# A change to a kernel

A Trainium2 kernel in raw Bass. Each change is traced through the code before it is run; then its result is given, and at the end why.

## The inputs

The reference program's inputs, by name, type and shape:

~~~text
x: float32 [4, 1024, 1024]
fside_BxSxS_0: float32 [4, 1024, 1024]
cond_512: float32 [4, 256]
L0_cond_w: float32 [1024]
L0_cond_u: float32 [1024]
L0_ffn_weight: float32 [1024, 1024]
L0_ffn_bias: float32 [1024]
~~~

## The kernel

This version passes the check below. Parts that the changes do not touch are left out, as marked.

~~~python
from contextlib import ExitStack
import concourse.bass as bass
from concourse import mybir
from concourse.alu_op_type import AluOpType as ALU
P = 128
F32 = mybir.dt.float32
F16 = mybir.dt.float16
BF16 = mybir.dt.bfloat16
ACT = mybir.ActivationFunctionType
AX = mybir.AxisListType
E30 = 10686474581524.463
CAP = 30.0
DEN_MIN = 1e-8
LN_BIAS = 2.0 ** -60
S_MIN = 2.0 ** -40
HI_SCALE = 2.0 ** -2
LO_GAIN = 2.0 ** 7
SIGN = 1.0
TINY = 2.0 ** -126
TINY_GAIN = 2.0 ** 24
SEED = 2
def bi_wkv_binary_ffn(nc, x, k, cond, w, u, weight, bias, out):
    B, T, C = x.shape
    CT = C // P
    TT = T // P
    H = 512
    NH = T // H
    TH = H // P
    N = B * CT
    LAG = CT + 1
    TD = cond.shape[1]
    LAST = N - CT
    NO = 4
    SOON = N - 6
    NX = 3
    NV = 3
    PLAIN = range(TT // 2, TT)
    assert T == C and NH == 2 and CT == 8 and N == 32
    MORE = {9: 0, 10: 2, 11: 5, 12: 7, 13: 9, 17: 19, 18: 21, 19: 23, 20: 26, 21: 28, 22: 30, 23: 32}
    def made(n):
        return 0 if n < LAG else MORE.get(n, 2 * (n - LAG + 1))
    def cleared(n):
        if n < LAG:
            return 0
        return made(n) if made(n) == made(n - 1) else made(n) - 1
    copied = {u - 1: n for n in range(LAST - 1) for u in range(cleared(n - 1), cleared(n))}
    STORED = {11: 23, 12: 24, 13: 24, 14: 25, 15: 25, 16: 26, 17: 26, 18: 27, 19: 28, 20: 28, 21: 29, 22: 29, 23: 30}
# ... lines 48 to 54 left out
    def summed(n):
        return [m for m in range(LAST) if added[m] == n]
    def hurried(n):
        return 2 <= n < LAST and n % 3 == 1
    def split(n):
        return hurried(n) or 2 <= n <= CT
    def ends(n):
        return range(2 * (n // 3 - 1), 2 * (n // 3)) if n % 3 == 0 and 3 <= n <= LAG else range(0)
    def put_off(n):
        return 0 < n < CT and n % 3 == 0
    def tile_of(a, n):
        return a.rearrange("b (q p) (c f) -> b c p q f", p=P, f=P)[n // CT, n % CT]
    with ExitStack() as ctx:
        def sb(name, shape, dt=F32):
            return ctx.enter_context(nc.sbuf_tensor(name, shape, dt))
        def ps(name, shape, dt=F32):
            return ctx.enter_context(nc.psum_tensor(name, shape, dt))
        def sem(name):
            return ctx.enter_context(nc.semaphore(name))
        k_nat = [sb(f"k_nat{p}", [P, TT, P]) for p in range(2)]
        x_nat = [sb(f"x_nat{p}", [P, TT, P]) for p in range(NX)]
        terms = sb("terms", [P, 2 + NV, T])
# ... lines 77 to 90 left out
        junk = o_nat[2][:, :, :].rearrange("p q f -> p (q f)")
        park = [acts[:, 0, 2 * q:2 * q + 2, :].rearrange("p i t -> p (i t)").bitcast(F32) for q in range(TH)]
        parks = acts[:, 0, 0:CT, :].rearrange("p i t -> p (i t)").bitcast(F32).rearrange("p (q c) -> p q c", q=TH)
        ident = sb("ident", [P, P])
        rows = x_end[0:3 * CT, 0, 0:P]
        wub = sb("wub", [P, 3 * CT])
        cond4 = x_end[0:B, 1, 0:TD]
        csum = sb("csum", [B, 1])
        ecs = sb("ecs", [P, B])
        tf1 = sb("tf1", [P, B])
# ... lines 101 to 104 left out
        eew = sb("eew", [P, CT])
        dec = sb("dec", [P, N])
        onem = sb("onem", [P, N])
        scl = sb("scl", [P, N])
# ... lines 109 to 120 left out
        sT = ps("sT", [P, T])
        prod = ps("prod", [P, NH, H])
        yT = ps("yT", [P, TH, P])
        cols = ps("cols", [P, H])
        cols_ps = cols[:, 0:2 * N].rearrange("p (a n) -> p a n", a=2)
        dec_ps, back_ps = cols_ps[:, 0, :], cols_ps[:, 1, :]
        wT = prod[:, :, :].rearrange("p h (c f) -> p (h c) f", f=P)
        x_turned = prod[:, :, :].rearrange("p h f -> p (h f)")
        wub_ps = yT[:, :, :].rearrange("p q f -> p (q f)")[:, 0:3 * CT]
        csum_ps = prod[:, 1, 0:B]
        s_par, s_cond, s_id, s_rows, s_wub, s_csum, s_every, s_ew, s_eew, s_ecs, s_const, s_ucol, s_dve, s_osc, s_gain, s_decays, s_iscl = (
            sem(a) for a in ("s_par", "s_cond", "s_id", "s_rows", "s_wub", "s_csum", "s_every", "s_ew", "s_eew", "s_ecs",
                             "s_const", "s_ucol", "s_dve", "s_osc", "s_gain", "s_decays", "s_iscl"))
        k_in, w_in, num_in = ([sem(f"{a}{p}") for p in range(2)] for a in ("k_in", "w_in", "num_in"))
        x_in = [sem(f"x_in{p}") for p in range(NX)]
        k_first = [sem(f"k_first{i}") for i in range(NH)]
        s_head, s_scl, s_lscl, s_capped = (sem(a) for a in ("s_head", "s_scl", "s_lscl", "s_capped"))
        o_out = [sem(f"o_out{p}") for p in range(NO)]
# ... lines 139 to 142 left out
        s_tail, s_plain = sem("s_tail"), sem("s_plain")
        num_last = [sem(f"num_last{i}") for i in range(NH)]
        s_soon = [sem(f"s_soon{i}") for i in range(N - SOON)]
        st = {a: sem("d_" + a) for a in (
            "kT", "below", "expE", "expU", "sig", "sT", "clamp", "val", "own", "Fd", "Fn", "starts", "yd", "yn", "den",
            "ln", "rec", "chk", "two", "inv", "gate", "base", "hi", "hib", "lo",
            "prod", "ev", "yT", "yc", "abs", "sgn", "wT", "xT", "rawT", "orow", "orow_sb", "early", "early_ev", "early_yT", "early_sb", "soon", "nat", "joined", "scaled",
            "last_half", "last_yn", "prior_up", "prior_down", "res", "prior_hi", "prior_hib", "prior_lo", "last_den", "last_ln", "last_rec", "last_chk", "last_inv", "last_gate",
            "last_base", "last_hi", "last_hib", "last_lo")}
        def seed(eng, *steps):
            for a in steps:
                eng.sem_inc(st[a], SEED)
        def done(eng, a, n):
            eng.wait_ge(st[a], n + 1 + SEED)
        def k_landed(eng, n):
            eng.wait_ge(k_in[n % 2], (n - 1 if n % 2 else n - 2) * 8 + 16)
        def landed(eng, sems, n, p):
            eng.wait_ge(sems[p], (n - p) * 8 + 16)
        def x_landed(eng, n):
            eng.wait_ge(x_in[n % NX], n // NX * 16 + 16)
        def flags(n):
            return dict(wt=int(n < CT), nxt=int(n + 1 < N), nxt3=int(n + 3 < N),
                        mid=int(1 <= n), low=int(2 <= n), late=int(LAG <= n))
        def run(step):
            for n in range(N):
                step(n, n % 2, **flags(n))
        yT_flat = yT[:, :, :].rearrange("p q f -> p (q f)")
        bank = [kT[:, 0:H], kT[:, H:T], prod[:, 0, :], yT_flat, prod[:, 1, :], cols[:, :], sT[:, H:T], sT[:, 0:H]]
        park_bank = 2 * [prod[:, 0, :], prod[:, 1, :], sT[:, 0:H], sT[:, H:T]]
        LATE = [9, 8, 11, 10, 13, 12, 15]
        tails = [bank[TT - 2][:, 0:H // 2], bank[3][:, 0:H // 2]]
        def made_in(u):
            if u == 4 * CT:
                return yT_flat
            return sT[:, u % 2 * H:(u % 2 + 1) * H] if u > 4 * CT and u // 2 % 2 else prod[:, u % 2, :]
        def parked(i):
            return CT - 4 + i // TH
        def time_half(i):
            return slice(H, T) if i == 0 else slice(0, H)
        def x_of(n):
            return x_end[:, n - SOON, :].rearrange("p (q f) -> p q f", q=TT) if n >= SOON else x_nat[n % NX][:, :, :]
        def x_flat(n):
            return x_end[:, n - SOON, :] if n >= SOON else x_nat[n % NX][:, :, :].rearrange("p q f -> p (q f)")
        def o_tail(j):
            if 3 <= j < TT - 2:
                return x_end[:, j - 3, :]
            if j == TT - 1:
                return x_end[:, 3, :]
            a = x_nat[(j + 2) % NX] if j < 3 else k_nat[0]
            return a[:, :, :].rearrange("p q f -> p (q f)")
        def rows_of(j):
            q = (j + TT // 2) % TT
            return slice(q * P, (q + 1) * P)
        def natural(a, j):
            return a[B - 1, rows_of(j), :]
        block = ctx.enter_context(nc.Block())
        @block.sync
        def _(sp):
            for i, a in enumerate((w, u, bias)):
                sp.dma_start(x_end[i * CT:(i + 1) * CT, 0, 0:P], a.rearrange("(c p) -> c p", p=P)).then_inc(s_par, 16)
            sp.dma_start(cond4, cond).then_inc(s_cond, 16)
            sp.wait_ge(s_par, 48)
            sp.wait_ge(s_cond, 16)
            sp.dma_start(k_nat[1][:, :, :], tile_of(k, 1)).then_inc(k_in[1], 16)
            def load_x(n):
                sp.dma_start(x_nat[n % NX][:, :, :], tile_of(x, n)).then_inc(x_in[n % NX], 16)
            def load_tail(j):
                sp.wait_ge(b_in[j], 16)
                sp.dma_start(o_tail(j), natural(out, j)).then_inc(t_in[j], 16)
            def fill(b, q):
                t = slice(q * P, (q + 1) * P)
                sp.dma_start(out[b, t, :], x[b, t, :]).then_inc(x_out[b], 16)
            def fill_last(j):
                sp.dma_start(natural(out, j), natural(x, j)).then_inc(t_out[j], 16)
            load_x(0)
            load_x(1)
            def step(n, p, wt, nxt, nxt3, mid, low, late):
                if wt:
                    done(sp, "wT", n - 2)
                    done(sp, "abs", n - 2)
                    sp.dma_start(w_nat[p][:, :], weight.rearrange("(o p) i -> o p i", p=P)[n])\
                      .then_inc(w_in[p], 16)
                if n == 0:
                    load_x(2)
                if mid and n + 2 < SOON:
                    done(sp, "sT", n - 1)
                    load_x(n + 2)
                if nxt3:
                    done(sp, "kT", n + 1)
                    sp.dma_start(k_nat[1 - p][:, :, :], tile_of(k, n + 3)).then_inc(k_in[1 - p], 16)
                if 1 <= n < 7:
                    sp.dma_start(x_of(SOON + n - 1), tile_of(x, SOON + n - 1)).then_inc(s_soon[n - 1], 16)
                if n == N - 3:
                    done(sp, "gate", SOON + 1)
                    load_tail(4)
                if n == N - 2:
                    done(sp, "gate", SOON + 2)
                    load_tail(5)
                    done(sp, "kT", N - 2)
                    load_tail(6)
                if n == N - 1:
                    done(sp, "gate", SOON + 3)
                    load_tail(7)
                if 1 <= n <= 3 * TT:
                    fill((n - 1) // TT, (n - 1) % TT)
                if 1 <= n <= TT:
                    fill_last(n - 1)
            run(step)
            for j in PLAIN[:-1]:
                done(sp, "res", 2 * j + 1)
                sp.dma_start(natural(out, j), o_tail(j)).then_inc(s_plain, 16)
            for i, (lo, hi) in enumerate(((H, C), (0, H // 2), (H // 2, H))):
                done(sp, "res", 2 * TT - 2 + i)
                sp.dma_start(natural(out, TT - 1)[:, lo:hi], o_tail(TT - 1)[:, lo:hi]).then_inc(s_plain, 16)
            sp.wait_ge(s_plain, 16 * len(PLAIN) + 32)
            for p in range(NO):
                sp.wait_ge(o_out[p], 16 * len(range(p, LAST, NO)))
            sp.wait_ge(s_tail, 16 * (TT - len(PLAIN)))
        @block.gpsimd
        def _(pool):
            seed(pool, "chk", "inv", "base", "lo")
            pool.memset(ident[:, :], 1.0).then_inc(s_id, 1)
            pool.wait_ge(s_id, 1)
            pool.affine_select(out=ident[:, :], in_=ident[:, :], compare_op=ALU.is_equal, fill=0.0, base=0,
                               pattern=[[-1, P]], channel_multiplier=1).then_inc(s_id, 1)
            pool.wait_ge(s_dve, 2)
            pool.tensor_scalar(gain[:, :], tf[:, :], 0.2 / HI_SCALE / (C * SIGN), 0.8 / HI_SCALE / (C * SIGN),
                               ALU.mult, ALU.add).then_inc(s_gain, 1)
# ... lines 271 to 277 left out
            def low_half(n, p):
                done(pool, "hib", n)
                pool.tensor_tensor(acts[:, 1, n % (2 * CT), :], wkv[p][:, :], rec[p][:, :], ALU.subtract)\
                    .then_inc(st["lo"], 1)
            def low_part(n, p, t):
                done(pool, "hib", n)
                return pool.tensor_tensor(acts[:, 1, n % (2 * CT), t], wkv[p][:, t], rec[p][:, t], ALU.subtract)
            def biases(j):
                pool.wait_ge(t_out[j], 16)
                pool.dma_start(natural(out, j), bias.unsqueeze(0).to_broadcast([P, C]), accum_op=ALU.add)\
                    .then_inc(b_in[j], 16)
            def store(m):
                done(pool, "yc", 2 * m + 1)
                pool.wait_ge(x_out[m // CT], 16 * TT)
                pool.dma_start(tile_of(out, m), o_nat[m % NO][:, :, :], accum_op=ALU.add)\
                    .then_inc(o_out[m % NO], 16)
            def last_num(i):
                t = time_half(i)
                pool.dma_start(ekv[(N - 1) % NV][:, t], own[1][:, t], accum_op=ALU.add).then_inc(num_last[i], 16)
            def base(n):
                done(pool, "gate", n)
                landed(pool, num_in, n, n % 2)
                pool.tensor_tensor(wkv[n % 2][:, :], wkv[n % 2][:, :], ekv[n % NV], ALU.mult).then_inc(st["base"], 1)
            def step(n, p, wt, nxt, nxt3, mid, low, late):
                W, R = wkv[1 - p][:, :], rec[1 - p][:, :]
                ready = summed(n)
                if low:
                    base(n - 2)
                if n <= LAST:
                    for m in ready[0:1]:
                        store(m)
                    ready = ready[1:]
                if 3 <= n < TT + 3:
                    biases(n - 3)
                if mid:
                    done(pool, "rec", n - 1)
                    done(pool, "lo", n - 3)
                    pool.tensor_tensor(W, euk[1 - p][:, :], R, ALU.mult).then_inc(st["chk"], 1)
                if split(n):
                    low_part(n - 2, p, slice(0, H))
                elif low:
                    low_half(n - 2, p)
                if mid:
                    done(pool, "two", n - 1)
                    pool.tensor_tensor(W, W, R, ALU.mult).then_inc(st["inv"], 1)
                if n == N - 1:
                    pool.wait_ge(st["last_yn"], 1)
                    last_num(0)
                    done(pool, "gate", n - 1)
                    landed(pool, num_in, n - 1, 1 - p)
                    pool.tensor_tensor(W[:, H:T], W[:, H:T], ekv[(n - 1) % NV][:, H:T], ALU.mult)\
                        .then_inc(st["prior_up"], 1)
                    pool.wait_ge(st["last_yn"], 2)
                    last_num(1)
                    return
                done(pool, "yn", n)
                pool.dma_start(ekv[n % NV], own[p][:, :], accum_op=ALU.add).then_inc(num_in[p], 16)
                if split(n):
                    done(pool, "den", n)
                    low_part(n - 2, p, slice(H, T)).then_inc(st["lo"], 1)
                for m in ready:
                    store(m)
            run(step)
            def join(j):
                pool.wait_ge(t_in[j], 16)
                pool.tensor_tensor(o_tail(j), o_tail(j), park[j - PLAIN[0]], ALU.add).then_inc(st["joined"], 1)
            def add_tail(j):
                done(pool, "res", 2 * j + 1)
                pool.wait_ge(b_in[j], 16)
                pool.dma_start(natural(out, j), o_tail(j), accum_op=ALU.add).then_inc(s_tail, 16)
# ... lines 348 to 358 left out
        def _(pe):
            seed(pe, "kT", "sT", "prod", "yT", "wT")
            def turn(dst, src, what, one):
                for q in range(src):
                    ins = pe.transpose(dst(q), what(q), one)
                return ins
            def k_turn(n, p):
                k_landed(pe, n)
                done(pe, "own", n - 1)
                turn(lambda q: kT[:, q * P:(q + 1) * P], TT, lambda q: k_nat[p][:, q, :],
                     ident[:, :]).then_inc(st["kT"], 1)
            def x_turn(i):
                pe.wait_ge(s_soon[i], 16)
                pe.wait_ge(st["soon"], i)
                turn(lambda q: x_turned[:, q * P:(q + 1) * P], TT, lambda q: x_of(SOON + i)[:, q, :],
                     ident[:, :]).then_inc(st["xT"], 1)
            def s_turn(n):
                done(pe, "sig", n if n < LAST - 1 else SOON - 1)
                done(pe, "gate", n - 1)
                turn(lambda q: sT[:, q * P:(q + 1) * P], TT, lambda q: x_of(n)[:, q, :],
                     ident[:, :]).then_inc(st["sT"], 1)
            def raw_turn(n):
                x_landed(pe, n)
                done(pe, "gate", LAST - 2)
                done(pe, "sig", n - 1)
                turn(lambda q: sT[:, q * P:(q + 1) * P], TT, lambda q: x_of(n)[:, q, :],
                     ident[:, :]).then_inc(st["rawT"], 1)
            def product(u, tiles):
                m, h = u // 2, u % 2
                for c in tiles:
                    for part, view in enumerate((sgn[:, :, :], sgn[:, :, :].bitcast(BF16))):
                        ins = pe.matmul(made_in(u), view[:, c, m % CT * P:m % CT * P + P],
                                        acts[:, part, m // CT % 2 * CT + c, h * H:(h + 1) * H],
                                        start=(part == 0 and c == 0), stop=(part == 1 and c == CT - 1))
                return ins
            def part(u, lo, hi):
                done(pe, "lo", u // (2 * CT) * CT + hi - 1)
                product(u, range(lo, hi))
            def rest(u):
                done(pe, "lo", u // (2 * CT) * CT + CT - 1)
                product(u, range(CT - 1, CT)).then_inc(st["prod"], 1)
            def unit(u):
                done(pe, "lo", u // (2 * CT) * CT + CT - 1)
                done(pe, "ev", u - 2 if u < 4 * CT else u - 4)
                product(u, range(CT)).then_inc(st["prod"], 1)
            def turned(u):
                if 0 <= u < 2 * LAST:
                    done(pe, "ev", u)
                    done(pe, "yc", u - 1)
                    turn(lambda q: yT[:, q, :], TH,
                         lambda q: y_fm[u // 2 % 2][:, u % 2 * H + q * P:u % 2 * H + (q + 1) * P],
                         ident[:, :]).then_inc(st["yT"], 1)
            def begun(i, lo, hi):
                done(pe, "lo", LAST + hi - 1)
                for c in range(lo, hi):
                    for part, view in enumerate((sgn[:, :, :], sgn[:, :, :].bitcast(BF16))):
                        ins = pe.matmul(park_bank[i], view[:, c, i * P:i * P + P],
                                        acts[:, part, LAST // CT % 2 * CT + c, 0:H],
                                        start=(part == 0 and c == 0), stop=(part == 1 and c == parked(i) - 1))
                if hi == parked(i):
                    ins.then_inc(st["early"], 1)
            def early_turn(i):
                pe.wait_ge(st["early_ev"], i + 1)
                done(pe, "yc", 47)
                pe.wait_ge(st["early_sb"], i)
                turn(lambda q: yT[:, q, :], TH,
                     lambda q: y_fm[i // 2 % 2][:, i % 2 * H + q * P:i % 2 * H + (q + 1) * P],
                     ident[:, :]).then_inc(st["early_yT"], 1)
            def across(v, dst, tiles, begin, end):
                for c in tiles:
                    for part, view in enumerate((sgn[:, :, :], sgn[:, :, :].bitcast(BF16))):
                        ins = pe.matmul(dst, acts[:, part, LAST // CT % 2 * CT + c, rows_of(v // 2)],
                                        view[:, c, v % 2 * H:(v % 2 + 1) * H],
                                        start=(begin and part == 0 and c == tiles[0]),
                                        stop=(end and part == 1 and c == tiles[-1]))
                return ins
            pe.wait_ge(s_id, 2)
            pe.wait_ge(s_par, 48)
            pe.transpose(wub_ps, rows, ident[0:3 * CT, 0:3 * CT]).then_inc(s_rows, 1)
            pe.wait_ge(s_csum, 1)
            pe.matmul(csum_ps, csum[:, 0:1].to_broadcast([B, P]), ident[0:B, 0:B], start=True, stop=True)\
              .then_inc(s_every, 1)
            for i in range(NH):
                pe.wait_ge(k_first[i], 16)
                for q in range(i * TH, (i + 1) * TH):
                    ins = pe.transpose(kT[:, q * P:(q + 1) * P], k_nat[0][:, q, :], ident[:, :])
                ins.then_inc(s_head if i == 0 else st["kT"], 1)
            def step(n, p, wt, nxt, nxt3, mid, low, late):
                if n == LAST:
                    raw_turn(LAST)
                    turned(4 * CT - 1)
                    k_turn(n + 1, 1 - p)
                    part(4 * CT + 1, 0, CT - 2)
                    raw_turn(LAST + 1)
                    done(pe, "ev", 4 * CT - 2)
                    part(4 * CT + 4, 0, CT - 2)
                    s_turn(LAST - 1)
                    done(pe, "yc", 4 * CT - 1)
                    part(4 * CT, 0, CT - 2)
                    for u in (4 * CT + 1, 4 * CT + 4, 4 * CT):
                        part(u, CT - 2, CT - 1)
                if n == LAST + 1:
                    done(pe, "gate", LAST - 1)
                    part(4 * CT + 2, 0, CT - 1)
                    k_turn(n + 1, 1 - p)
                    part(4 * CT + 3, 0, CT - 1)
                    rest(4 * CT)
                    rest(4 * CT + 1)
                    rest(4 * CT + 2)
                    turned(4 * CT)
                    rest(4 * CT + 3)
                    rest(4 * CT + 4)
                    turned(4 * CT + 1)
                    unit(4 * CT + 5)
                if n == LAST + 2:
                    turned(34)
                    unit(38)
                    k_turn(n + 1, 1 - p)
                    turned(35)
                    unit(39)
                    turned(36)
                    unit(40)
                    turned(37)
                if n == LAST + 3:
                    unit(41)
                    k_turn(n + 1, 1 - p)
                    turned(38)
                    unit(42)
                    turned(39)
                    unit(43)
                    turned(40)
                    unit(44)
                if n == LAST + 4:
                    turned(41)
                    k_turn(n + 1, 1 - p)
                    unit(45)
                    turned(42)
                    unit(46)
                    turned(43)
                    unit(47)
                    turned(44)
                if n == LAST + 5:
                    begun(0, 0, 3)
                    k_turn(n + 1, 1 - p)
                    turned(45)
                    begun(1, 0, 3)
# ... lines 505 to 559 left out
                if wt:
# ... lines 561 to 564 left out
                    turn(lambda c: wT[:, c, :], CT, lambda c: w_nat[p][:, c * P:(c + 1) * P],
                         ident[:, :]).then_inc(st["wT"], 1)
                if not wt and not late:
                    done(pe, "sgn", CT - 1)
                    pe.wait_ge(s_osc, 1)
                    turn(lambda c: prod[:, c // TH, c % TH * P:(c % TH + 1) * P], CT,
                         lambda c: oscale[:, LAST + c:LAST + c + 1].to_broadcast([P, P]),
                         ident[:, :]).then_inc(st["orow"], 1)
                    pe.wait_ge(st["orow_sb"], 1)
            run(step)
            def opened(v, hi):
                across(v, bank[v], range(hi), True, False)
            def sixth(*results):
                done(pe, "lo", N - 3)
                for v in results:
                    across(v, bank[v], range(CT - 3, CT - 2), False, False)
            pe.wait_ge(st["early_ev"], 5)
            opened(2, CT - 3)
            early_turn(4)
            pe.wait_ge(st["early_ev"], 6)
            opened(4, CT - 3)
            pe.wait_ge(st["early_ev"], 7)
            opened(7, CT - 3)
            early_turn(5)
            pe.wait_ge(st["early_ev"], 8)
            opened(6, CT - 3)
            done(pe, "own", N - 1)
            opened(0, CT - 3)
            early_turn(6)
            opened(1, CT - 3)
            early_turn(7)
            sixth(0, 1, 2, 4, 6, 7)
            pe.wait_ge(st["early_sb"], CT)
            opened(3, CT - 2)
            pe.wait_ge(st["last_yn"], 2)
            opened(5, CT - 2)
            def ended(v, lo):
                across(v, bank[v % TT], range(lo, CT), v >= TT, True).then_inc(st["nat"], 1)
            pe.wait_ge(st["prior_lo"], 1)
            for v in range(TT // 2):
                across(v, bank[v], range(CT - 2, CT - 1), False, False)
            pe.wait_ge(st["last_lo"], 1)
            for v in range(TT // 2):
                ended(v, CT - 1)
            for v in range(TT // 2, TT):
                ended(v, CT - 2)
            pe.wait_ge(st["prior_lo"], 2)
            pe.wait_ge(st["last_lo"], 2)
            for v in LATE:
                done(pe, "res", v - TT)
                ended(v, parked(v % 2 * TH))
            for f, tail in enumerate(tails):
                done(pe, "res", TT + LATE.index(TT + 3))
                for c in range(parked(0), CT):
                    for part, view in enumerate((sgn[:, :, :], sgn[:, :, :].bitcast(BF16))):
                        ins = pe.matmul(tail, acts[:, part, LAST // CT % 2 * CT + c, rows_of(TT - 1)],
                                        view[:, c, f * H // 2:(f + 1) * H // 2],
                                        start=(c == parked(0) and part == 0), stop=(c == CT - 1 and part == 1))
                ins.then_inc(st["nat"], 1)
        @block.scalar
        def _(act):
            seed(act, "below", "expE", "expU", "sig", "ln", "rec", "two", "hi", "hib", "ev", "yc", "abs", "sgn")
            for i in range(NH):
                act.dma_start(k_nat[0][:, i * TH:(i + 1) * TH, :], tile_of(k, 0)[:, i * TH:(i + 1) * TH, :])\
                   .then_inc(k_first[i], 16)
            act.preload_act_table_set("natural_log_exp_and_others")
            act.wait_ge(s_wub, 1)
            act.activation(ew[:, :], wub[:, 0:CT], ACT.Exp).then_inc(s_ew, 1)
            act.wait_ge(s_ew, 1)
            act.activation(eew[:, :], ew[:, :], ACT.Exp, scale=-1.0).then_inc(s_eew, 1)
            act.wait_ge(s_every, 1)
            act.activation(ecs[:, :], csum_ps, ACT.Exp, scale=-1.0).then_inc(s_ecs, 1)
            def below(n, p):
                done(act, "kT", n)
                done(act, "den", n - 2)
                act.activation(ek[p], kT[:, :], ACT.Relu, scale=-1.0, bias=cap[:, 0:1]).then_inc(st["below"], 1)
            def exp_e(n, p):
                act.wait_ge(s_capped, 1)
                done(act, "below", n - 1)
                act.activation(ek[p], ek[p], ACT.Exp, scale=-1.0, bias=capped[:, n:n + 1]).then_inc(st["expE"], 1)
            def exp_u(n, p):
                act.activation(euk[p][:, :], kT[:, :], ACT.Exp, bias=ucol[:, n:n + 1]).then_inc(st["expU"], 1)
            def evac(u):
                m, h = u // 2, u % 2
                act.wait_ge(s_osc, 1)
                done(act, "prod", u)
                if u >= 4:
                    done(act, "yT", u - 4)
                act.activation(y_fm[m % 2][:, h * H:(h + 1) * H], made_in(u), ACT.Identity,
                               scale=oscale[:, m:m + 1], bias=bcol[:, m:m + 1]).then_inc(st["ev"], 1)
            def pair(u):
                m = u // 2
                done(act, "prod", u + 1)
                done(act, "yT", u - 3)
                act.activation(y_fm[m % 2][:, :], sT[:, :] if m % 2 else x_turned, ACT.Identity,
                               scale=oscale[:, m:m + 1], bias=bcol[:, m:m + 1]).then_inc(st["ev"], 2)
            def y_copy(u):
                m, h = u // 2, u % 2
                if h == 0 and m >= NO:
                    act.wait_ge(o_out[m % NO], m // NO * 16)
                done(act, "yT", u)
                act.copy(o_nat[m % NO][:, h * TH:(h + 1) * TH, :], yT[:, :, :]).then_inc(st["yc"], 1)
            def clear(lo, hi):
                for u in range(lo, hi):
                    evac(u)
                    if u >= 1:
                        y_copy(u - 1)
            def inverse(n, p):
                done(act, "den", n)
                done(act, "lo", n - 2)
                act.activation(rec[p][:, :], euk[p][:, :], ACT.Ln, bias=lnb[:, 0:1]).then_inc(st["ln"], 1)
                done(act, "ln", n)
                act.activation(rec[p][:, :], rec[p][:, :], ACT.Exp, scale=-1.0).then_inc(st["rec"], 1)
            def halves(n, p):
                if n >= 2 * CT:
                    done(act, "prod", n // CT * 2 * CT - 2 * CT - 1)
                high = acts[:, 0, n % (2 * CT), :]
                act.mul(high, wkv[p][:, :], 1.0 / LO_GAIN).then_inc(st["hi"], 1)
                done(act, "hi", n)
                act.mul(rec[p][:, :], high, LO_GAIN).then_inc(st["hib"], 1)
            def sums(n, p):
                landed(act, w_in, n, p)
                done(act, "abs", n - 1)
                act.activation(junk, w_nat[p][:, :], ACT.Abs, accum_out=asum[:, n:n + 1])\
                   .then_inc(st["abs"], 1)
            def signs(n):
                done(act, "wT", n)
                act.activation(sgn[:, :, n * P:(n + 1) * P], wT, ACT.Sign, scale=TINY_GAIN, bias=tiny[:, 0:1])\
                   .then_inc(st["sgn"], 1)
            def end_gate(i):
                act.wait_ge(st["xT"], i + 1)
                act.activation(x_end[:, i, :], x_turned, ACT.Sigmoid).then_inc(st["soon"], 1)
            def raw_gate(n):
                act.wait_ge(st["rawT"], n - LAST + 1)
                act.activation(x_flat(n), sT[:, :], ACT.Sigmoid).then_inc(st["sig"], 1)
            def early_evac(i):
                act.wait_ge(st["early"], i + 1)
                if i >= 4:
                    act.wait_ge(st["early_yT"], i - 3)
                else:
                    done(act, "yT", 44 + i)
                act.activation(y_fm[i // 2 % 2][:, i % 2 * H:(i % 2 + 1) * H], park_bank[i], ACT.Identity,
                               scale=oscale[:, LAST + i:LAST + i + 1]).then_inc(st["early_ev"], 1)
            def early_copy(i):
                act.wait_ge(st["early_yT"], i + 1)
                act.copy(parks[:, :, i * P:(i + 1) * P], yT[:, :, :]).then_inc(st["early_sb"], 1)
            act.wait_ge(s_dve, 4)
            act.copy(dec_ps, dec[:, :]).then_inc(s_decays, 1)
            act.wait_ge(s_const, 3)
            act.wait_ge(s_ucol, 2)
            act.wait_ge(s_head, 1)
            act.activation(ek[0][:, 0:H], kT[:, 0:H], ACT.Exp)
            done(act, "kT", 0)
            act.activation(ek[0][:, H:T], kT[:, H:T], ACT.Exp).then_inc(st["expE"], 1)
            act.activation(euk[0][:, :], kT[:, :], ACT.Exp, bias=ucol[:, 0:1]).then_inc(st["expU"], 1)
            act.dma_start(k_nat[0][:, :, :], tile_of(k, 2)).then_inc(k_in[0], 16)
            act.wait_ge(s_scl, 1)
            act.activation(lscl[:, :], scl[:, :], ACT.Ln).then_inc(s_lscl, 1)
            act.wait_ge(s_lscl, 1)
            act.activation(iscl[:, :], lscl[:, :], ACT.Exp, scale=-1.0).then_inc(s_lscl, 1)
            def step(n, p, wt, nxt, nxt3, mid, low, late):
                if mid:
                    inverse(n - 1, 1 - p)
                if n == LAST:
                    y_copy(30)
                if n == LAST + 2:
                    y_copy(34)
                    pair(36)
                if n == LAST + 3:
                    y_copy(37)
                if n == LAST + 4:
                    y_copy(41)
                if n == LAST + 5:
                    y_copy(44)
                    pair(46)
                if n == LAST + 6:
                    early_copy(0)
                    early_evac(2)
                if n == LAST + 7:
                    early_evac(7)
                hasty = hurried(n)
                if hasty:
                    done(act, "base", n - 2)
                    halves(n - 2, p)
                sooner = min(made(n - 1), cleared(n - 1) + 1)
                if late and n < LAST and not hasty:
                    clear(cleared(n - 1), sooner)
                if n == LAST:
                    act.preload_act_table_set("sigmoid_and_others")
                if low and not hasty:
                    done(act, "base", n - 2)
                    halves(n - 2, p)
                if n == LAST + 6:
                    early_copy(1)
                    early_evac(3)
                if n == LAST + 7:
                    early_copy(5)
                if n == LAST:
                    raw_gate(LAST)
                if mid:
                    done(act, "chk", n - 1)
                    act.activation(wkv[1 - p][:, :], wkv[1 - p][:, :], ACT.Copy,
                                   scale=-HI_SCALE * LO_GAIN, bias=2.0 * HI_SCALE * LO_GAIN).then_inc(st["two"], 1)
                if not wt and not late:
                    done(act, "abs", CT - 1)
                    act.wait_ge(s_gain, 1)
                    for b in range(B):
                        ins = act.activation(oscale[:, b * CT:(b + 1) * CT], asum[:, :], ACT.Identity,
                                             scale=gain[:, b:b + 1])
                    ins.then_inc(s_osc, 1)
                if n == LAST:
                    y_copy(4 * CT - 1)
                    raw_gate(LAST + 1)
                    act.preload_act_table_set("natural_log_exp_and_others")
                if late and hasty:
# ... lines 780 to 844 left out
                if not wt and not late:
                    act.wait_ge(st["orow"], 1)
                    act.copy(orow[:, 0:H], prod[:, 0, :])
                    act.copy(orow[:, H:C], prod[:, 1, :]).then_inc(st["orow_sb"], 1)
                if late and n < LAST:
                    clear(later, cleared(n))
# ... lines 851 to 853 left out
            def last_inverse(i):
                t = time_half(i)
                act.wait_ge(st["last_den"], i + 1)
                act.activation(rec[1][:, t], euk[1][:, t], ACT.Ln, bias=lnb[:, 0:1]).then_inc(st["last_ln"], 1)
                act.wait_ge(st["last_ln"], i + 1)
                act.activation(rec[1][:, t], rec[1][:, t], ACT.Exp, scale=-1.0).then_inc(st["last_rec"], 1)
            def last_halves(i):
                t = time_half(i)
                high = acts[:, 0, (N - 1) % (2 * CT), t]
                act.wait_ge(st["last_base"], i + 1)
                act.mul(high, wkv[1][:, t], 1.0 / LO_GAIN).then_inc(st["last_hi"], 1)
                act.wait_ge(st["last_hi"], i + 1)
                act.mul(rec[1][:, t], high, LO_GAIN).then_inc(st["last_hib"], 1)
            def prior_halves(i):
                t = time_half(i)
                high = acts[:, 0, (N - 2) % (2 * CT), t]
                act.wait_ge(st["prior_up" if i == 0 else "prior_down"], 1)
                act.mul(high, wkv[0][:, t], 1.0 / LO_GAIN).then_inc(st["prior_hi"], 1)
                act.wait_ge(st["prior_hi"], i + 1)
                act.mul(rec[0][:, t], high, LO_GAIN).then_inc(st["prior_hib"], 1)
            done(act, "lo", N - 3)
            last_inverse(0)
            last_inverse(1)
            prior_halves(0)
            last_halves(0)
            prior_halves(1)
            last_halves(1)
        @block.vector
        def _(dve):
            seed(dve, "clamp", "val", "own", "Fd", "Fn", "starts", "yd", "yn", "den", "gate", "res")
            c = [0]
            def link(ins):
                c[0] += 1
                ins.then_inc(s_dve, 1)
                dve.wait_ge(s_dve, c[0])
            def per_batch(col):
                return col.unsqueeze(1).to_broadcast([P, B, CT])
            dve.memset(lnb[:, :], LN_BIAS).then_inc(s_const, 1)
            dve.memset(tiny[:, :], TINY).then_inc(s_const, 1)
            dve.memset(cap[:, :], CAP).then_inc(s_const, 1)
            dve.wait_ge(s_cond, 16)
            dve.tensor_reduce(csum[:, :], cond4, AX.X, ALU.add).then_inc(s_csum, 1)
            dve.wait_ge(s_rows, 1)
            dve.tensor_copy(wub[:, :], wub_ps).then_inc(s_wub, 1)
            dve.wait_ge(s_wub, 1)
            dve.tensor_copy(ucol[:, :].rearrange("p (b c) -> p b c", b=B), per_batch(wub[:, CT:2 * CT]))\
               .then_inc(s_ucol, 1)
            dve.tensor_copy(bcol[:, :].rearrange("p (b c) -> p b c", b=B), per_batch(wub[:, 2 * CT:3 * CT]))\
               .then_inc(s_ucol, 1)
            dve.wait_ge(s_ecs, 1)
            link(dve.tensor_scalar(tf1[:, :], ecs[:, :], 1.0, None, ALU.add))
            link(dve.reciprocal(tf[:, :], tf1[:, :]))
            link(dve.tensor_scalar(half[:, :], tf[:, :], 0.5, 0.5, ALU.mult, ALU.add))
            dve.wait_ge(s_eew, 1)
            link(dve.tensor_tensor(dec[:, :].rearrange("p (b c) -> p b c", b=B), per_batch(eew[:, :]),
                                   half[:, :].unsqueeze(2).to_broadcast([P, B, CT]), ALU.mult))
            link(dve.tensor_scalar(onem[:, :], dec[:, :], -1.0, 1.0, ALU.mult, ALU.add))
            link(dve.scalar_tensor_tensor(scl[:, :], dec[:, :], 1.0, onem[:, :], ALU.add, ALU.mult))
            dve.tensor_scalar(scl[:, :], scl[:, :], S_MIN, None, ALU.max).then_inc(s_scl, 1)
            dve.wait_ge(s_scl, 1)
            link(dve.reciprocal(back[:, :], scl[:, :]))
            def shares():
                link(dve.tensor_tensor(back_ps, back[:, :], dec[:, :], ALU.mult))
            def forward(buf, n, kind):
                d = dec_ps[:, n:n + 1].to_broadcast([P, T])
                dve.tensor_tensor_scan(buf, d, buf, 0.0, ALU.mult, ALU.add).then_inc(st["F" + kind], 1)
            def starts(n, p):
                done(dve, "Fd", n)
                done(dve, "Fn", n)
                dve.tensor_tensor(y_start[:, :].unsqueeze(2), terms[:, p:3 + n % NV:2 + n % NV - p, T - 1:T],
                                  back_ps[:, n:n + 1].unsqueeze(1).to_broadcast([P, 2, 1]), ALU.mult)\
                   .then_inc(st["starts"], 1)
            def backward(buf, n, kind):
                d = dec_ps[:, n:n + 1].to_broadcast([P, T])
                i = 0 if kind == "d" else 1
                done(dve, "starts", n)
                dve.tensor_tensor_scan(buf[:, ::-1], d, buf[:, ::-1], y_start[:, i:i + 1], ALU.mult, ALU.add)\
                   .then_inc(st["y" + kind], 1)
            def gate(n):
                done(dve, "inv", n)
                if n < LAST:
                    done(dve, "sT", n)
                elif n < SOON:
                    done(dve, "sig", n)
                else:
                    dve.wait_ge(st["soon"], n - SOON + 1)
                W = wkv[n % 2][:, :]
                dve.scalar_tensor_tensor(W, W, HI_SCALE * LO_GAIN / DEN_MIN, sT[:, :] if n < LAST else x_flat(n),
                                         ALU.min, ALU.mult).then_inc(st["gate"], 1)
            def step(n, p, wt, nxt, nxt3, mid, low, late):
                E, V, U = ek[p], ekv[n % NV], euk[p][:, :]
                done(dve, "expE", n)
                if n == 0:
                    dve.tensor_scalar(E, E, E30, scl[:, 0:1], ALU.min, ALU.mult).then_inc(st["clamp"], 1)
                    shares()
                    done(dve, "clamp", 0)
                done(dve, "base", n - NV)
                done(dve, "expU", n)
                dve.tensor_tensor(V, E, kT[:, :], ALU.mult).then_inc(st["val"], 1)
                if low:
                    landed(dve, num_in, n - 2, p)
                dve.scalar_tensor_tensor(own[p][:, :], U, E30, kT[:, :], ALU.min, ALU.mult)\
                   .then_inc(st["own"], 1)
                if n == 0:
                    dve.wait_ge(s_decays, 1)
                forward(E, n, "d")
                done(dve, "val", n)
                forward(V, n, "n")
                starts(n, p)
                if n == N - 1:
                    return
                backward(V, n, "n")
                backward(E, n, "d")
                done(dve, "yd", n)
                dve.scalar_tensor_tensor(U, U, E30, E, ALU.min, ALU.add).then_inc(st["den"], 1)
                if mid:
                    gate(n - 1)
            run(step)
            S = HI_SCALE * LO_GAIN
            def last_den(i):
                t = time_half(i)
                dve.scalar_tensor_tensor(euk[1][:, t], euk[1][:, t], E30, ek[1][:, t], ALU.min, ALU.add)\
                   .then_inc(st["last_den"], 1)
            def last_yn(i):
                t = time_half(i)
                V, d = ekv[(N - 1) % NV], dec_ps[:, N - 1:N].to_broadcast([P, H])
                if i == 0:
                    done(dve, "starts", N - 1)
                dve.tensor_tensor_scan(V[:, t][:, ::-1], d, V[:, t][:, ::-1], y_start[:, 1 - i:2 - i],
                                       ALU.mult, ALU.add).then_inc(st["last_yn" if i else "last_half"], 1)
                if i == 0:
                    done(dve, "yd", N - 1)
                    dve.wait_ge(st["last_half"], 1)
                    dve.tensor_copy(y_start[:, 0:1], V[:, H:H + 1]).then_inc(st["last_yn"], 1)
                    dve.wait_ge(st["last_yn"], 1)
            def last_chk(i):
                t = time_half(i)
                dve.wait_ge(st["last_rec"], i + 1)
                dve.scalar_tensor_tensor(wkv[1][:, t], euk[1][:, t], -S, rec[1][:, t], ALU.mult, ALU.mult)\
                   .then_inc(st["last_chk"], 1)
            def last_inv(i):
                t = time_half(i)
                dve.wait_ge(st["last_chk"], i + 1)
                dve.scalar_tensor_tensor(wkv[1][:, t], wkv[1][:, t], 2.0 * S, rec[1][:, t], ALU.add, ALU.mult)\
                   .then_inc(st["last_inv"], 1)
            def last_gate(i):
                t = time_half(i)
                W = wkv[1][:, t]
                dve.wait_ge(st["last_inv"], i + 1)
                dve.wait_ge(st["soon"], N - SOON)
                dve.scalar_tensor_tensor(W, W, S / DEN_MIN, x_end[:, N - 1 - SOON, t], ALU.min, ALU.mult)\
                   .then_inc(st["last_gate"], 1)
            def last_base(i):
                t = time_half(i)
                W = wkv[1][:, t]
                dve.wait_ge(st["last_gate"], i + 1)
                dve.wait_ge(num_last[i], 16)
                dve.tensor_tensor(W, W, ekv[(N - 1) % NV][:, t], ALU.mult).then_inc(st["last_base"], 1)
            def prior_down():
                W = wkv[0][:, 0:H]
                done(dve, "gate", N - 2)
                landed(dve, num_in, N - 2, 0)
                dve.tensor_tensor(W, W, ekv[(N - 2) % NV][:, 0:H], ALU.mult).then_inc(st["prior_down"], 1)
            def prior_lo(i):
                t = time_half(i)
                dve.wait_ge(st["prior_hib"], i + 1)
                dve.tensor_tensor(acts[:, 1, (N - 2) % (2 * CT), t], wkv[0][:, t], rec[0][:, t], ALU.subtract)\
                   .then_inc(st["prior_lo"], 1)
            def last_lo(i):
                t = time_half(i)
                dve.wait_ge(st["last_hib"], i + 1)
                dve.tensor_tensor(acts[:, 1, (N - 1) % (2 * CT), t], wkv[1][:, t], rec[1][:, t], ALU.subtract)\
                   .then_inc(st["last_lo"], 1)
# ... lines 1027 to 1051 left out
            def plain(i, v, a, o):
                dve.wait_ge(st["nat"], TT + i + 1)
                dve.tensor_tensor(a, a, orow[:, o], ALU.mult).then_inc(st["scaled"], 1)
                dve.wait_ge(st["scaled"], i + 1)
                dve.wait_ge(st["joined"], v // 2 - PLAIN[0] + 1)
                dve.tensor_tensor(o_tail(v // 2)[:, o], a, o_tail(v // 2)[:, o], ALU.add).then_inc(st["res"], 1)
# ... lines 1058 to 1061 left out
_INS = ["x", "fside_BxSxS_0", "cond_512", "L0_cond_w", "L0_cond_u", "L0_ffn_weight", "L0_ffn_bias"]
_OUTS = [((4, 1024, 1024), "float32")]
def kernel(**inputs):
# ... lines 1065 to 1070 left out
    for name in _INS:
        a = _np.ascontiguousarray(inputs[name])
        arrays[f"in_{name}_dram"] = a
        args.append(nc.dram_tensor(f"in_{name}_dram", a.shape, _mybir.dt.from_np(a.dtype), kind="ExternalInput").ap())
    for i, (shape, dtype) in enumerate(_OUTS):
        dt = _mybir.dt.from_np(_np.dtype(dtype))
        args.append(nc.dram_tensor(f"out_{i}_dram", shape, dt, kind="ExternalOutput").ap())
# ... lines 1078 to 1081 left out
~~~

## The check

Each version is built for the chip and then run in the instruction-level simulator with its race detector on. The run must end, and the outputs must be finite and agree with the reference within bounds. A version can fail by a data race, a semaphore race, a deadlock, NaN or inf, wrong values, a read of memory that it has not written, or a refusal by the build. The simulator fills memory that was never written with NaN and refuses most reads of bytes that still belong to an earlier tile.

## Change 1, to the kernel above

~~~diff
--- before.py
+++ after.py
@@ -198,6 +198,7 @@
         block = ctx.enter_context(nc.Block())
         @block.sync
         def _(sp):
+            sp.dma_start(k_nat[0][:, 0:TH, :], tile_of(k, 0)[:, 0:TH, :]).then_inc(k_first[0], 16)
             for i, a in enumerate((w, u, bias)):
                 sp.dma_start(x_end[i * CT:(i + 1) * CT, 0, 0:P], a.rearrange("(c p) -> c p", p=P)).then_inc(s_par, 16)
             sp.dma_start(cond4, cond).then_inc(s_cond, 16)
@@ -435,14 +436,16 @@
             pe.wait_ge(s_id, 2)
             pe.wait_ge(s_par, 48)
             pe.transpose(wub_ps, rows, ident[0:3 * CT, 0:3 * CT]).then_inc(s_rows, 1)
-            pe.wait_ge(s_csum, 1)
-            pe.matmul(csum_ps, csum[:, 0:1].to_broadcast([B, P]), ident[0:B, 0:B], start=True, stop=True)\
-              .then_inc(s_every, 1)
-            for i in range(NH):
+            def head(i):
                 pe.wait_ge(k_first[i], 16)
                 for q in range(i * TH, (i + 1) * TH):
                     ins = pe.transpose(kT[:, q * P:(q + 1) * P], k_nat[0][:, q, :], ident[:, :])
                 ins.then_inc(s_head if i == 0 else st["kT"], 1)
+            head(0)
+            pe.wait_ge(s_csum, 1)
+            pe.matmul(csum_ps, csum[:, 0:1].to_broadcast([B, P]), ident[0:B, 0:B], start=True, stop=True)\
+              .then_inc(s_every, 1)
+            head(1)
             def step(n, p, wt, nxt, nxt3, mid, low, late):
                 if n == LAST:
                     raw_turn(LAST)
@@ -624,9 +627,7 @@
         @block.scalar
         def _(act):
             seed(act, "below", "expE", "expU", "sig", "ln", "rec", "two", "hi", "hib", "ev", "yc", "abs", "sgn")
-            for i in range(NH):
-                act.dma_start(k_nat[0][:, i * TH:(i + 1) * TH, :], tile_of(k, 0)[:, i * TH:(i + 1) * TH, :])\
-                   .then_inc(k_first[i], 16)
+            act.dma_start(k_nat[0][:, TH:TT, :], tile_of(k, 0)[:, TH:TT, :]).then_inc(k_first[1], 16)
             act.preload_act_table_set("natural_log_exp_and_others")
             act.wait_ge(s_wub, 1)
             act.activation(ew[:, :], wub[:, 0:CT], ACT.Exp).then_inc(s_ew, 1)
@@ -708,14 +709,14 @@
             def early_copy(i):
                 act.wait_ge(st["early_yT"], i + 1)
                 act.copy(parks[:, :, i * P:(i + 1) * P], yT[:, :, :]).then_inc(st["early_sb"], 1)
-            act.wait_ge(s_dve, 4)
-            act.copy(dec_ps, dec[:, :]).then_inc(s_decays, 1)
             act.wait_ge(s_const, 3)
             act.wait_ge(s_ucol, 2)
             act.wait_ge(s_head, 1)
             act.activation(ek[0][:, 0:H], kT[:, 0:H], ACT.Exp)
             done(act, "kT", 0)
             act.activation(ek[0][:, H:T], kT[:, H:T], ACT.Exp).then_inc(st["expE"], 1)
+            act.wait_ge(s_dve, 4)
+            act.copy(dec_ps, dec[:, :]).then_inc(s_decays, 1)
             act.activation(euk[0][:, :], kT[:, :], ACT.Exp, bias=ucol[:, 0:1]).then_inc(st["expU"], 1)
             act.dma_start(k_nat[0][:, :, :], tile_of(k, 2)).then_inc(k_in[0], 16)
             act.wait_ge(s_scl, 1)
@@ -913,6 +914,7 @@
             dve.wait_ge(s_scl, 1)
             link(dve.reciprocal(back[:, :], scl[:, :]))
             def shares():
+                dve.wait_ge(s_decays, 1)
                 link(dve.tensor_tensor(back_ps, back[:, :], dec[:, :], ALU.mult))
             def forward(buf, n, kind):
                 d = dec_ps[:, n:n + 1].to_broadcast([P, T])
~~~

### Trace

1. Hunks in order.
- H1, sync: loads `k_nat[0][:, 0:TH, :]` first, incrementing `k_first[0]` by 16.
- H2, PE: `head(0)` moves ahead of `pe.wait_ge(s_csum, 1)` and the `csum_ps` matmul; `head(1)` follows. Touches `kT`, `prod[:, 1, 0:B]`, `s_head`, `st["kT"]`, `s_every`.
- H3, ACT: keeps only the load of `k_nat[0][:, TH:TT, :]` on `k_first[1]`.
- H4, ACT: `wait_ge(s_dve, 4)` and `act.copy(dec_ps, dec)` move behind the two exps into `ek[0]`. Touches `cols`, `s_decays`, `expE`.
- H5, DVE: `shares()` gains `dve.wait_ge(s_decays, 1)` before writing `back_ps`.

2. H1 and H3. TH = 512/128 = 4 and TT = 8, so the slices 0:4 and 4:8 equal the old `i * TH:(i + 1) * TH` for i = 0, 1. Both are plain fp32 copies, on SP and ACT. Each `k_first[i]` gets one DMA and reaches 16, which `head(i)` waits for. `s_par` (48) and `s_cond` (16) keep their counts.

3. Is the SP load ordered against the later overwrite `act.dma_start(k_nat[0][:, :, :], tile_of(k, 2))`? The chain: SP DMA, `pe.wait_ge(k_first[0], 16)`, transposes q = 0..3, then q = 4..7, whose last increments `st["kT"]` to SEED + 1 = 3. ACT runs `done(act, "kT", 0)`, a wait for 0 + 1 + 2 = 3, before it issues that DMA. The Trainium skill ("PSUM — Partial Sum Buffer") states that matmuls start and complete in program order, so value 3 also covers the reads of q = 0..3. The overwrite comes after both halves have landed and been read.

4. H2, waits. PE order: `s_id` 2, `s_par` 48, `wub_ps` transpose (`s_rows`), `k_first[0]`, four transposes (`s_head` = 1), `s_csum`, matmul (`s_every` = 1), `k_first[1]`, four transposes. `k_first[0]` depends only on SP's first instruction, and `s_csum` only on `s_cond`. No cycle arises.

5. H2, banks. `head(0)` writes `kT[:, 0:512]`, 512 fp32, one 2 KiB bank; `head(1)` writes the second. The declaration of `kT` is left out. The matmul writes bank 1 of `prod`, a separate tensor, with `start=True, stop=True`, so no accumulation group is interleaved. ACT's read of `csum_ps` stays behind `s_every`. Its read of `kT[:, 0:H]` behind `s_head` may overlap `head(1)`, which writes the other bank.

6. H4, deadlock? ACT now needs `s_const` 3, `s_ucol` 2, `s_head` 1 and `kT` 3 before `s_dve` 4. The first two come from early DVE lines needing only `s_cond` and `s_rows`. `s_dve` = 4 is the fourth link (tf1, tf, half, dec), needing `s_ecs` and `s_eew`, which ACT increments earlier. DVE continues through links 5 to 7 and `s_scl`, waits `expE` ≥ 3, issues the clamp, then waits `s_decays`. ACT reaches the copy needing only link 4. DVE's wait is met.

7. H4 against H5, bank `cols`. `dec_ps` is columns 0:32 and `back_ps` columns 32:64 of `cols` [128, 512], the same bank. The Trainium skill's PSUM page states that two engines colliding on one bank and quadrant fail even at disjoint columns. Before, the ACT copy preceded the instruction incrementing `expE`. Now `expE` fires first, so `done(dve, "expE", 0)` no longer covers it. The new `dve.wait_ge(s_decays, 1)` stands before the `back_ps` write, and the increment is attached to the copy itself. The two writes are ordered.

8. Readers of `dec_ps`. `forward(E, 0, "d")` follows `dve.wait_ge(s_decays, 1)`; n = 1 to 31 come later on DVE. `s_decays` has a single increment, so both waits see the same event. PE writes `cols` as `bank[5]` only in `opened(5, ...)`, behind `last_yn` 2.

9. Is `act.wait_ge(s_dve, 4)` ambiguous when executed later? `s_dve` may then read 4 to 7. All increments come from DVE, each followed by DVE's own wait in `link`, so value 4 is always the write of `dec`. Link 8 (`shares`) cannot precede it, as it needs `s_decays`. `dec` has no later writer in the printed lines.

10. Neighbours of the moved lines. The removed position took the `s_dve` 4 wait away from the two exps. They read `kT` and write `ek[0]`, a view whose definition is left out; nothing printed touches it earlier. The clamp waits on `expE`. The `euk[0]` exp needs `ucol` (`s_ucol` 2) and `kT` (3), both waited for already. The copy shares no bytes with either neighbour. `lscl` stays behind `s_scl`.

11. Left out: parts of the PE and ACT `step` bodies; they follow these prologues, whose semaphore totals are unchanged.

12. No fault is found in the printed lines. The riskiest new access is the DVE write of `back_ps` against the delayed ACT write of `dec_ps` in one bank, closed by `dve.wait_ge(s_decays, 1)` in `shares()`. The forecast is a pass.

Verdict before the run: it passes the check (chance of passing: 90 in 100).

### Result

The version passed the check.

## Why change 1 passed

A near version failed with a data race:

~~~text
PsumBankConflict: PSUM bank conflict (core 0): DVE WRITE(cols) and the earlier Activation WRITE(cols) both use PSUM bank 7, partitions 0-31, and nothing orders them: the earlier instruction is Activation instruction #9 and engine DVE is only synchronized with Activation instructions through #6.
Prior Instruction I-3103 : ACT TensorCopy wait:S[s_dve]>=4 out=[dt.float32@cols_set:[[512, 128], [1, 32]]] in=[dt.float32@dec_set:[[32, 128], [1, 32]]]  update:S[s_decays]++1
Current Instruction I-4176 : DVE TensorTensor out=[dt.float32@cols_set+32:[[512, 128], [1, 32]]] in=[dt.float32@back_set:[[32, 128], [1, 32]], dt.float32@dec_set:[[32, 128], [1, 32]]] op=AluOpType.mult  update:S[s_dve]++1
~~~

From that version to this one:

~~~diff
--- before.py
+++ after.py
@@ -437,12 +437,14 @@
             pe.wait_ge(s_par, 48)
             pe.transpose(wub_ps, rows, ident[0:3 * CT, 0:3 * CT]).then_inc(s_rows, 1)
-            pe.wait_ge(s_csum, 1)
-            pe.matmul(csum_ps, csum[:, 0:1].to_broadcast([B, P]), ident[0:B, 0:B], start=True, stop=True)\
-              .then_inc(s_every, 1)
-            for i in range(NH):
+            def head(i):
                 pe.wait_ge(k_first[i], 16)
                 for q in range(i * TH, (i + 1) * TH):
                     ins = pe.transpose(kT[:, q * P:(q + 1) * P], k_nat[0][:, q, :], ident[:, :])
                 ins.then_inc(s_head if i == 0 else st["kT"], 1)
+            head(0)
+            pe.wait_ge(s_csum, 1)
+            pe.matmul(csum_ps, csum[:, 0:1].to_broadcast([B, P]), ident[0:B, 0:B], start=True, stop=True)\
+              .then_inc(s_every, 1)
+            head(1)
             def step(n, p, wt, nxt, nxt3, mid, low, late):
                 if n == LAST:
@@ -714,8 +716,8 @@
             done(act, "kT", 0)
             act.activation(ek[0][:, H:T], kT[:, H:T], ACT.Exp).then_inc(st["expE"], 1)
+            act.wait_ge(s_dve, 4)
+            act.copy(dec_ps, dec[:, :]).then_inc(s_decays, 1)
             act.activation(euk[0][:, :], kT[:, :], ACT.Exp, bias=ucol[:, 0:1]).then_inc(st["expU"], 1)
             act.dma_start(k_nat[0][:, :, :], tile_of(k, 2)).then_inc(k_in[0], 16)
-            act.wait_ge(s_dve, 4)
-            act.copy(dec_ps, dec[:, :]).then_inc(s_decays, 1)
             act.wait_ge(s_scl, 1)
             act.activation(lscl[:, :], scl[:, :], ACT.Ln).then_inc(s_lscl, 1)
@@ -913,4 +915,5 @@
             link(dve.reciprocal(back[:, :], scl[:, :]))
             def shares():
+                dve.wait_ge(s_decays, 1)
                 link(dve.tensor_tensor(back_ps, back[:, :], dec[:, :], ALU.mult))
             def forward(buf, n, kind):
~~~

The weakest place was the PSUM tile `cols`. `dec_ps` is columns 0:32 and `back_ps` columns 32:64 of a [128, 512] fp32 tile, 2 KiB per partition, one bank. The Trainium skill ("PSUM — Partial Sum Buffer") gives the rule: two engines on one bank and quadrant collide even at disjoint columns, so such accesses need a semaphore. The message agrees.

In the original kernel `act.copy(dec_ps, dec[:, :])` stood ahead of the exp that increments `st["expE"]`, and DVE ran `done(dve, "expE", n)` before `shares()`. The change puts the copy behind that exp, so this cover is gone.

The near version had the copy behind that exp too, and `shares()` without a wait. Its message names the pair: I-3103, the ACT copy into `cols_set`, and I-4176, the DVE multiply into `cols_set+32`, both in bank 7, with DVE synchronized with ACT only through #6 and the copy at #9. The existing `dve.wait_ge(s_decays, 1)` before `forward(E, n, "d")` comes after `shares()` and could not order them.

The added `dve.wait_ge(s_decays, 1)` in `shares()` waits for the increment attached to the copy. Moving the copy ahead of the `euk[0]` exp still leaves it behind `expE`, so that move alone likely closes nothing (not run). The simulator pass settles nothing about the chip.

The trace in hindsight. Step 7 decided it: it found that `expE` no longer covers the copy into `dec_ps` and that the new wait in `shares()` orders the two writes to `cols`, the pair that the near version's message names. One statement in step 8 is false: `opened(5, ...)` is not the only PE write of `bank[5]`. `ended(v, ...)` also writes `bank[v % TT]`, which is `cols` for v = 5 and for v = 13 in `LATE`. Both come later in PE's order, behind the same wait for `last_yn` 2, so the step's conclusion stands. Step 5 rested on the left-out declaration of `kT` for its bank split, step 10 on the left-out definition of `ek`, and step 11 on the left-out parts of the PE and ACT `step` bodies. The pass settles these three doubts for the simulator: no conflict or race was reported there.

To carry over. When a PSUM write on one engine moves behind the increment that another engine waits on, list that engine's next accesses to the same bank, disjoint columns included. Check that a wait that covers the moved instruction, such as one on its own semaphore, stands before the first of them.
